# A change to a kernel

A Trainium2 kernel in raw Bass. Each change is traced through the code before it is run; then its result is given, and at the end why.

## The inputs

From the reference program:

~~~python
kernel_name = 'mk_adaln_d2_jaxref_r8_f7e1dc'
~~~

The reference program's inputs, by name, type and shape:

~~~text
L0_attn_hidden_states: float32 [2, 1024, 256]
L0_attn_in_proj_w: float32 [1024, 256]
L0_attn_conv_w: float32 [512, 4]
L0_attn_conv_b: float32 [512]
L0_attn_x_proj_w: float32 [48, 512]
L0_attn_dt_proj_w: float32 [512, 16]
L0_attn_dt_proj_b: float32 [512]
L0_attn_A_log: float32 [512, 16]
L0_attn_D: float32 [512]
L0_attn_out_proj_w: float32 [256, 512]
L0_ffn_router_w: float32 [8, 256]
L0_ffn_gate_w: float32 [8, 688, 256]
L0_ffn_up_w: float32 [8, 688, 256]
L0_ffn_down_w: float32 [8, 256, 688]
L0_c: float32 [2, 256]
L0_wmod: float32 [256, 1536]
L1_attn_Wq: float32 [3, 256, 256]
L1_attn_Wk: float32 [3, 256, 256]
L1_attn_Wv: float32 [3, 256, 256]
L1_attn_fc_w: float32 [256, 256]
L1_attn_fc_b: float32 [256]
L1_ffn_norm1_w: float32 [256]
L1_ffn_norm2_w: float32 [256]
L1_ffn_wq: float32 [256, 2048]
L1_ffn_wk: float32 [256, 512]
L1_ffn_wv: float32 [256, 512]
L1_ffn_wo: float32 [2048, 256]
L1_ffn_gate_w: float32 [256, 8]
L1_ffn_w1: float32 [8, 256, 512]
L1_ffn_w3: float32 [8, 256, 512]
L1_ffn_w2: float32 [8, 512, 256]
L1_c: float32 [2, 256]
L1_wmod: float32 [256, 1536]
~~~

## The kernel

This version passes the check below. Parts that the changes do not touch are left out, as marked.

~~~python
from contextlib import ExitStack, contextmanager
import numpy as np
import concourse.bass as bass
from concourse import mybir
P = 128
F32 = mybir.dt.float32
BF16 = mybir.dt.bfloat16
F32R = mybir.dt.float32r
I32 = mybir.dt.int32
U32 = mybir.dt.uint32
ALU = mybir.AluOpType
ACT = mybir.ActivationFunctionType
AX_X = mybir.AxisListType.X
B, L, D = 2, 1024, 256
NT = B * L // P
TB = L // P
KC = D // P
EPS = 1e-5
DI, NS, DTR, DC = 512, 16, 16, 4
CD = DI // P
EXP = 8
SLOT_TILES = 2 * NT + EXP - 1
# ... lines 23 to 26 left out
class Own:
    def __init__(self, eng, sem):
        self.eng, self.sem, self.base, self.n = eng, sem, 0, 0
    def mark(self, ins):
        ins.then_inc(self.sem, 1)
        self.n += 1
# ... lines 33 to 49 left out
def flat(ap):
    return ap.rearrange("p a b -> p (a b)")
# ... lines 52 to 84 left out
def modulation(nc, g, layer, c_in, wmod, first=None):
    ctx = ExitStack()
    with ctx:
        sb = lambda n, s, d=F32: ctx.enter_context(nc.sbuf_tensor(f"m{layer}_{n}", s, d))
        sem = lambda n: ctx.enter_context(nc.semaphore(f"m{layer}_{n}"))
        cT, sc, w = sb("cT", [P, KC, B]), sb("sc", [P, KC, B]), sb("w", [P, KC, 6 * D])
        sign, size = sb("sign", [P, B, 2, D]), sb("size", [P, B, 2, D])
        s_in, s_silu, s_mm, s_raw = g.mod_sems
        s_own = sem("own")
# ... lines 94 to 97 left out
        def _(sp):
            with nc.allow_non_contiguous_dma(reason="256 values"):
                for b in range(B):
                    for k in range(KC):
                        sp.dma_start(cT[:, k, b:b + 1], c_in[b, k * P:(k + 1) * P].rearrange("(p a) -> p a", a=1)).then_inc(s_in, 16)
            sp.dma_start(w[:, :, :], wmod.rearrange("(k p) n -> p k n", p=P)).then_inc(s_in, 16)
# ... lines 104 to 112 left out
        def _(act):
            act.wait_ge(s_in, (layer + 1) * LOADED)
            act.activation(sc[:, :, :], cT[:, :, :], ACT.Silu).then_inc(s_silu, 1)
            act_sqrt(act, g.nrm, g, 1)
            for b in range(B):
                act.wait_ge(s_mm, layer * B + b + 1)
                act.activation(mod[:, b, :], ps[:, 4 * b:4 * b + 3, :].rearrange("p a n -> p (a n)"),
                               ACT.Copy).then_inc(s_raw, 1)
        @block.tensor
        def _(pe):
            pe.wait_ge(s_silu, layer + 1)
# ... lines 124 to 130 left out
        def _(dve):
# ... lines 132 to 135 left out
            dve.wait_ge(s_raw, (layer + 1) * B)
# ... lines 137 to 147 left out
def mamba(nc, g, w_in, conv_w, conv_b, xproj, dtw, dtb, a_log, dskip, w_out):
    ctx = ExitStack()
    with ctx:
        sb = lambda n, s, d=F32: ctx.enter_context(nc.sbuf_tensor(f"mb_{n}", s, d))
        sem = lambda n: ctx.enter_context(nc.semaphore(f"mb_{n}"))
# ... lines 153 to 164 left out
        xn = bb[:, 0:2, :].rearrange("p a (t d) -> p (a t) d", d=D)
# ... lines 166 to 172 left out
        parts = sb("parts", [96, L], BF16)
        dbx, h = sb("dbx", [P, 2, L]), sb("h", [P, 2, L])
        s_in = sem("in")
        s_own = sem("own")
        s_sel = sem("sel")
        s_pad = sem("pad")
        s_am = sem("am")
        s_xn = sem("xn")
# ... lines 181 to 184 left out
        s_xd, s_parts = sem("xd"), sem("parts")
# ... lines 186 to 192 left out
        s_op, s_res = sem("op"), sem("res")
# ... lines 194 to 197 left out
        def _(sp):
# ... lines 199 to 204 left out
            for dst, src in loads:
                sp.dma_start(dst, src).then_inc(s_in, 16)
            sp.wait_ge(s_in, 16 * len(loads))
        LOADED = 160
        @block.vector
        def _(dve):
# ... lines 211 to 213 left out
            dve.memset(xp[:, :, 0:DC - 1], 0.0).then_inc(s_pad, 1)
            with dve.Fori(0, B) as b, own.turn(b, B, TB + 1 + CD * 2 + 4 + CD + CD * (NS + 1) + TB):
# ... lines 216 to 222 left out
                dve.tensor_tensor(xn, xn, over(modvec(mod, b, SA), TB), ALU.add).then_inc(s_xn, 1)
                for k in range(CD):
                    dve.wait_ge(s_tap, b * CD + k + 1)
                    for tap in range(DC - 1):
                        ins = dve.scalar_tensor_tensor(xc[:, k, :], xp[:, k, tap:tap + L], cw[:, k, tap:tap + 1],
# ... lines 228 to 239 left out
                dve.tensor_tensor(parts[64:96, :], rest, mid[:, :], ALU.subtract).then_inc(s_parts, 1)
# ... lines 241 to 247 left out
                with dve.Fori(0, CD) as k, own.turn(k, CD, NS + 1):
# ... lines 249 to 265 left out
                    dve.tensor_tensor(xk, xk, flat(z[:, ds(k), :]), ALU.mult).then_inc(s_gated, 1)
                for j in range(TB):
                    dve.wait_ge(s_op, b * TB + j + 1)
                    if j:
                        dve.wait_ge(s_res, 1 + b * TB + j)
                    xj = flat(x[:, ds(b * TB + j), :])
                    own(dve.tensor_tensor(h[:, 0, 0:D], ps[:, j, 0:D], modvec(mod, b, GA), ALU.mult))
                    dve.tensor_tensor(xj, xj, h[:, 0, 0:D], ALU.add).then_inc(s_res, 1)
                dve.wait_ge(s_res, 1 + b * TB + TB)
        @block.scalar
        def _(act):
            act.wait_ge(s_in, LOADED)
            act.activation(sel[:, :], sel_f[:, :], ACT.Copy).then_inc(s_sel, 1)
            act.activation(am[:, :, :], am[:, :, :], ACT.Exp).then_inc(s_am, 1)
            act.wait_ge(s_am, 1)
            act.activation(am[:, :, :], am[:, :, :], ACT.Copy, scale=-1.0).then_inc(s_am, 1)
            act.wait_ge(s_am, 2)
            act.wait_ge(s_pad, 1)
            with act.Fori(0, B) as b:
                for q in range(4):
                    act.wait_ge(s_tr, b * 4 + q + 1)
                    act.activation(hT[:, q // 2, (q % 2) * 512:(q % 2) * 512 + 512], ps[:, q, :], ACT.Copy).then_inc(s_hT, 1)
                for e in range(16):
                    act.wait_ge(s_ip, b * 16 + e + 1)
                    c, t = e // 2, e % 2
                    if c < CD:
                        act.activation(xp[:, c, DC - 1 + t * 512:DC - 1 + (t + 1) * 512], ps[:, e % 8, :],
                                       ACT.Copy).then_inc(s_xp, 1)
                    else:
                        act.activation(z[:, c - CD, t * 512:(t + 1) * 512], ps[:, e % 8, :], ACT.Silu).then_inc(s_z, 1)
                    if c < CD and t:
                        act.wait_ge(s_xp, b * 8 + e + 1)
                        act.activation(xc[:, c, :], xp[:, c, DC - 1:], ACT.Identity, bias=cb[:, c:c + 1],
                                       scale=cw[:, c, DC - 1:DC]).then_inc(s_tap, 1)
                for k in range(CD):
                    act.wait_ge(s_conv, b * CD + k + 1)
                    act.activation(xa[:, k, :], xc[:, k, :], ACT.Silu).then_inc(s_xa, 1)
# ... lines 303 to 306 left out
                for k in range(CD):
                    act.wait_ge(s_abs, b * CD + k + 1)
                    act.activation(abs_v[:, k, :], abs_v[:, k, :], ACT.Exp, scale=-1.0).then_inc(s_exp, 1)
# ... lines 310 to 313 left out
                for n in range(0, NS, 2):
                    act.wait_ge(s_bps, b * NS + n + 1)
                    act.activation(bb[:, n, :], pair(n % 4), ACT.Copy).then_inc(s_bb[0], 1)
                for half in s_bb:
                    act.wait_ge(half, (b + 1) * HALF)
                with act.Fori(0, CD) as k:
                    act.wait_ge(s_gated, 1 + b * CD + k)
                    for n in range(NS):
# ... lines 322 to 324 left out
                        act.activation(pair(2 + n % 2), flat(xp[:, ds(k), DC - 1:]), ACT.Exp,
                                       scale=flat(am[:, ds(k), n:n + 1])).then_inc(s_da, 1)
# ... lines 327 to 338 left out
        def _(pe):
            pe.wait_ge(s_in, LOADED)
            pe.wait_ge(s_sel, 1)
            with pe.Fori(0, B) as b:
                pe.wait_ge(s_xn, b + 1)
                pe.wait_ge(s_res, 1 + b * TB)
# ... lines 345 to 381 left out
                with pe.Fori(0, CD) as k:
                    for half in s_bb:
                        pe.wait_ge(half, (b + 1) * HALF)
                    def c_row(n, t, at):
                        pe.wait_ge(s_g, 1 + 2 * at + (t + 1 if n else 0))
                        pe.matmul(ps[:, t, :], sel[:, NS + n:NS + n + 1].to_broadcast([96, P]),
                                  parts[:, t * 512:(t + 1) * 512], start=True, stop=True).then_inc(s_c, 1)
# ... lines 389 to 421 left out
        names = "abc"[:len(shape)]
        return v.rearrange("p (" + " ".join(names) + ") -> p " + " ".join(names), **dict(zip(names[:-1], shape[:-1])))
def spread(ap, n):
    p, d = ap.shape
    return ap.rearrange("p (d a) -> p d a", a=1).to_broadcast([p, d, n])
# ... lines 427 to 434 stand in the diff
        sb = lambda n, s, d=F32: ctx.enter_context(nc.sbuf_tensor(f"e{layer}_{n}", s, d))
        sem = lambda n: g.moe_sems[n]
        x, mod, ps, ident = g.x, g.mod, g.ps, g.ident
        FB = 1 if F <= 512 else 2
        FN = F // FB
# ... lines 440 to 443 left out
        S = SLOT_TILES
        W = D + EXP
        RING = 4
        NG = NT // 4
        ROWS = B * L
        wg, wu = sb("wg", [P, EXP, KC, F]), sb("wu", [P, EXP, KC, F])
        wd = sb("wd", [P, EXP, NF, D])
        xn = sb("xn", [P, NT, W])
        nrm = norm_buffers(sb, f"e{layer}_n")
# ... lines 453 to 459 stand in the diff
        c = Carve(work[:, :])
        xTg = c([2, KC, 4 * P])
        c = Carve(work[:, :])
        xT, hT = c([2, KC * P]), c([2, NF * P])
        hid = sb("hid", [P, 2 * F + 2 * D])
        c = Carve(hid[:, :])
        sg, hh, yo = c([F]), c([F]), c([2, D])
        c = Carve(hid[:, :])
        lg, tk, hot, incl = c([EXP, NT]), c([EXP, NT]), c([2, EXP, NT]), c([EXP, NT])
        posr, slot, hs2, cmp = c([EXP, NT]), c([EXP, NT]), c([2, EXP, NT]), c([EXP, NT])
        wsum = c([2, EXP, NT])
        c = Carve(hid[:, :])
        cmpt, idv, id1, pad = c([S, EXP - 1]), c([2, S]), c([S]), c([S])
# ... lines 473 to 479 stand in the diff
        top, ex, den, prob = sb("top", [P, 2, NT]), sb("ex", [P, NT]), sb("den", [P, NT]), sb("prob", [P, 2, NT])
        slotf, tilef, inf = sb("slotf", [P, 2 * NT]), sb("tilef", [P, 2 * NT]), sb("inf", [P, 2 * NT])
# ... lines 482 to 487 stand in the diff
        warm = sb("warm", [P, 1])
# ... lines 489 to 497 stand in the diff
        s_tr, s_xT, s_lg, s_lgT, s_bt = sem("tr"), sem("xT"), sem("lg"), sem("lgT"), sem("bt")
# ... lines 499 to 505 stand in the diff
        NIN = 2 + (norm_w is not None)
        WPER = 16 * (3 + (FULL < NF))
        @block.sync
        def _(sp):
            sp.dma_start(cst[:, :], g.d["moec"]).then_inc(s_in, 16)
# ... lines 511 to 518 stand in the diff
                sp.dma_start(wd[:, e, 0:FULL, :], down_w[e, 0:FULL * P].rearrange("(c p) d -> p c d", p=P)).then_inc(s_w[e], 16)
                if FULL < NF:
                    sp.dma_start(wd[0:F - FULL * P, e, FULL, :], down_w[e, FULL * P:F]).then_inc(s_w[e], 16)
            weights(0)
            weights(1)
            if hs is None:
                sp.wait_ge(s_xn, 1)
            else:
                sp.wait_ge(s_nrm, NG)
            sp.dma_start(rows[0:ROWS, 0:D].rearrange("(j p) d -> p j d", p=P), xn[:, :, 0:D]).then_inc(s_rows, 16)
# ... lines 529 to 546 stand in the diff
                for b in range(B):
                    v = slice(b * TB, (b + 1) * TB)
                    pool.tensor_tensor(res[:, v, :], hs[:, v, :], over(mod[:, b, GB * D:(GB + 1) * D], TB),
                                       ALU.mult).then_inc(s_pad, 1)
# ... lines 551 to 574 stand in the diff
            for r in range(NG):
                act.wait_ge(s_tr, r + 1)
                if r >= 2:
                    act.wait_ge(s_lg, r - 1)
                if hs is None:
                    act.wait_ge(s_modT, 1)
                for k in range(KC):
                    if hs is None:
                        q = (r // (NG // B)) * 2 * KC + k
                        ins = act.activation(xTg[:, r % 2, k, :], ps[:, 2 * (r % 2) + k, :], ACT.Identity,
                                             bias=modT[:, q + KC:q + KC + 1], scale=modT[:, q:q + 1])
                    else:
                        ins = act.activation(xTg[:, r % 2, k, :], ps[:, 2 * (r % 2) + k, :], ACT.Copy)
                ins.then_inc(s_xT, 1)
                if r >= 1:
                    act.wait_ge(s_lg, r)
                    if r >= 3:
                        act.wait_ge(s_bt, r - 2)
                    act.activation(lgT[:, (r - 1) % 2, :], ps[0:EXP, 4 + (r - 1) % 2, :], ACT.Copy).then_inc(s_lgT, 1)
            act.wait_ge(s_lg, NG)
            act.wait_ge(s_bt, NG - 2)
            act.activation(lgT[:, (NG - 1) % 2, :], ps[0:EXP, 4 + (NG - 1) % 2, :], ACT.Copy).then_inc(s_lgT, 1)
# ... lines 597 to 605 stand in the diff
                    act.wait_ge(s_h, i)
                act.activation(sg.rearrange("p (a n) -> p a n", a=FB), ps[:, 0:FB, 0:FN], ACT.Silu).then_inc(s_sg, 1)
                act.wait_ge(s_thp, i + 1)
                if i >= 2:
                    act.wait_ge(s_y, i - 1)
                for a in range(2):
                    n = HALF if a == 0 else NF - HALF
                    ins = act.activation(hT[:, i % 2, a * HALF * P:(a * HALF + n) * P], ps[:, 4 + a, 0:n * P], ACT.Copy)
                ins.then_inc(s_hts, 1)
        @block.tensor
        def _(pe):
            if hs is None:
                for b in range(B):
# ... lines 619 to 624 left out
            pe.wait_ge(s_in, 16 * NIN)
            def turn(r):
# ... lines 627 to 629 left out
                for k in range(KC):
                    for t in range(4):
                        tr = pe.transpose(ps[:, 2 * (r % 2) + k, t * P:(t + 1) * P],
                                          xn[:, 4 * r + t, k * P:(k + 1) * P], ident[:, :])
                tr.then_inc(s_tr, 1)
            def logits(r):
# ... lines 636 to 638 left out
                for k in range(KC):
                    mm = pe.matmul(ps[0:EXP, 4 + r % 2, :], rw[:, k, :], xTg[:, r % 2, k, :], start=(k == 0), stop=(k == KC - 1))
                mm.then_inc(s_lg, 1)
            def back(r):
                pe.wait_ge(s_lgT, r + 1)
                if r == 0 and hs is None:
                    pe.wait_ge(s_modT, 1)
                for t in range(4):
                    tr = pe.transpose(ps[:, 6, (4 * r + t) * EXP:(4 * r + t + 1) * EXP], lgT[:, r % 2, t * P:(t + 1) * P],
                                      ident[0:EXP, 0:EXP])
# ... lines 649 to 662 left out
            pe.wait_ge(s_v0, 1)
# ... lines 664 to 676 left out
            def gate_up(i, e):
# ... lines 678 to 688 left out
                mm.then_inc(s_gu, 1)
# ... lines 690 to 718 left out
        def _(dve):
# ... lines 720 to 731 left out
            else:
                dve_rstd(dve, own, hs, nrm, g, 1, True)
                dve.wait_ge(s_in, 16 * NIN)
                own.wait()
                for j in range(NT):
                    ins = dve.scalar_tensor_tensor(xn[:, j, 0:D], hs[:, j, :], rstd[:, j:j + 1], nwb[:, :], ALU.mult, ALU.mult)
                    if j % 4 == 3:
                        ins.then_inc(s_nrm, 1)
            dve.wait_ge(s_in, 16 * NIN)
# ... lines 741 to 744 left out
            if hs is None:
                for b in range(B):
                    h = xn[:, b * TB:(b + 1) * TB, 0:D]
                    dve.wait_ge(s_tr, (b + 1) * NG // B)
                    own(dve.tensor_tensor(h, h, over(mod[:, b, CB * D:(CB + 1) * D], TB), ALU.mult))
                    ins = dve.tensor_tensor(h, h, over(mod[:, b, SB * D:(SB + 1) * D], TB), ALU.add)
                ins.then_inc(s_xn, 1)
            col = lambda ap: ap.rearrange("p (e j) -> p e j", e=EXP)
            byj = lambda ap: ap.rearrange("p e j -> p j e")
            dve.wait_ge(s_bt, NG)
            own(dve.tensor_copy(lg, ps[:, 6, 0:P].rearrange("p (j e) -> p e j", e=EXP)))
            for k in range(2):
                own(dve.tensor_reduce(top[:, k, :], byj(lg), AX_X, ALU.max))
                own(dve.tensor_tensor(tk, lg, over(top[:, k, :], EXP), ALU.is_equal))
                own(dve.tensor_tensor(tk, tk, spread(e8, NT), ALU.mult))
                own(dve.tensor_reduce(den[:, :], byj(tk), AX_X, ALU.max))
                own(dve.tensor_tensor(hot[:, k, :, :], spread(e8, NT), over(den[:, :], EXP), ALU.is_equal))
# ... lines 762 to 769 left out
            for k in range(2):
                own.mark(dve.tensor_tensor(wsum[:, k, :, :], hot[:, k, :, :], over(prob[:, k, :], EXP), ALU.mult))
            own.wait()
            if hs is None:
                dve.wait_ge(s_xn, 1)
            dve.tensor_tensor(xn[:, :, D:W], byj(wsum[:, 0, :, :]), byj(wsum[:, 1, :, :]), ALU.add).then_inc(s_wt, 1)
            dve.wait_ge(s_rank, 1)
            own(dve.tensor_tensor_scan(flat(incl), segm, ps[:, 7, P:2 * P], 0.0, ALU.mult, ALU.add))
            own.mark(dve.tensor_tensor(posr, incl, col(ps[:, 7, P:2 * P]), ALU.subtract))
            own(dve.tensor_tensor(cmp, incl[:, :, NT - 1:NT].to_broadcast([P, EXP, NT]), over(row16, EXP), ALU.is_gt))
            own.mark(dve.tensor_tensor(posr, posr, col(ps[:, 7, 0:P]), ALU.add))
            own(dve.tensor_reduce(cnt[:, :], cmp, AX_X, ALU.add))
            own(dve.tensor_tensor_scan(first8[:, 1:EXP], ones[:, 0:EXP - 1], cnt[:, 0:EXP - 1], 0.0, ALU.mult, ALU.add))
            own(dve.scalar_tensor_tensor(slot, spread(first8[:, :], NT), float(P), posr, ALU.mult, ALU.add))
            for k in range(2):
                own.mark(dve.tensor_tensor(hs2[:, k, :, :], hot[:, k, :, :], slot, ALU.mult))
            own.wait()
            for k in range(2):
                own.mark(dve.tensor_reduce(slotf[:, k * NT:(k + 1) * NT], byj(hs2[:, k, :, :]), AX_X, ALU.add))
            own.wait()
            own(dve.tensor_scalar(tilef[:, :], slotf[:, :], 1.0 / P, 0.5 / P - 0.5, ALU.mult, ALU.add))
# ... lines 791 to 797 stand in the diff
            own.wait()
            dve.wait_ge(s_oht, 1)
            for k in range(2):
                own.mark(dve.tensor_tensor(v[:, 1, k * NT:(k + 1) * NT, :], oht[:, k * NT:(k + 1) * NT, :], spread(jcol, S), ALU.mult))
            own.wait()
            for q in range(4):
                dve.tensor_tensor(ohs[:, 8 * q:8 * q + 8, :], over(iota, 8), spread(inf[:, 8 * q:8 * q + 8], P),
                                  ALU.is_equal).then_inc(s_ohs, 1)
            own(dve.tensor_tensor(cmpt, spread(row40, EXP - 1), over(first8[:, 1:EXP], S), ALU.is_ge))
            own(dve.tensor_reduce(texp_f[:, :], cmpt, AX_X, ALU.add))
# ... lines 808 to 818 stand in the diff
            own(dve.tensor_tensor(ohe[:, :, :], over(e8, S), spread(texp_f[:, :], EXP), ALU.is_equal))
            def take_x(i):
                dve.wait_ge(s_xtp, i + 1)
                if i >= 2:
                    dve.wait_ge(s_gu, i - 1)
                dve.tensor_copy(xT[:, i % 2, :], ps[:, 7, 0:D]).then_inc(s_xts, 1)
                dve.wait_ge(s_xin[i % RING], 16 * (i // RING + 1))
                if i > 0:
                    dve.wait_ge(s_ws, i)
                own(dve.tensor_tensor(wsel[:, :], xin[:, i % RING, D:W], ohe[:, i, :], ALU.mult))
# ... lines 829 to 835 stand in the diff
                dve.wait_ge(s_ws, i + 1)
                dve.scalar_tensor_tensor(yo[:, i % 2, :], ps[:, 6, 0:D], wcol[:, i:i + 1], yo[:, i % 2, :],
                                         ALU.mult, ALU.mult).then_inc(s_ys, 1)
            def hidden(i):
                dve.wait_ge(s_sg, i + 1)
                if i > 0:
                    dve.wait_ge(s_thp, i)
                dve.tensor_tensor(hh.rearrange("p (a n) -> p a n", a=FB), sg.rearrange("p (a n) -> p a n", a=FB),
                                  ps[:, 2:2 + FB, 0:FN], ALU.mult).then_inc(s_h, 1)
            take_x(0)
            for i in range(S):
                if i + 1 < S:
                    take_x(i + 1)
                hidden(i)
# ... lines 850 to 855 stand in the diff
    with ctx:
        sb = lambda n, s, d=F32: ctx.enter_context(nc.sbuf_tensor(f"a1_{n}", s, d))
        sem = lambda n: ctx.enter_context(nc.semaphore(f"a1_{n}"))
        x, mod, ps, ident = g.x, g.mod, g.ps, g.ident
        SCALE = 1.0 / float(np.sqrt(np.float32(D)))
        w = {n: sb("w" + n, [P, KC, AH * D]) for n in "qkv"}
# ... lines 862 to 865 left out
        hT = [sb("hT" + half, [P, KC, L], F32R) for half in ("hi", "lo")]
        wh = [sb("w" + half, [P, 3, KC, D], F32R) for half in ("hi", "lo")]
        qT, kT = ([sb(n + half, [P, 2, KC, L], F32R) for half in ("hi", "lo")] for n in ("qT", "kT"))
        v = sb("v", [P, 2, TB, D])
        e = sb("e", [P, 2, L])
        xn = flat(e[:, :, :]).rearrange("p (a b) -> p a b", a=TB)
# ... lines 872 to 874 left out
        eh = [sb("e" + half, [P, RING, L], F32R) for half in ("hi", "lo")]
# ... lines 876 to 879 left out
        s_in, s_own, s_xn = sem("in"), sem("own"), sem("xn")
# ... lines 881 to 886 left out
        s_aT, s_res = sem("aT"), sem("res")
        block = ctx.enter_context(nc.Block())
# ... lines 889 to 891 left out
        def pair(i):
            return flat(ps[:, 2 * i:2 * i + 2, :])
# ... lines 894 to 905 left out
        def _(sp):
            for n, src in (("q", wq), ("k", wk), ("v", wv)):
                sp.dma_start(w[n][:, :, :], src.rearrange("(k p) n -> p k n", p=P)).then_inc(s_in, 16)
            sp.dma_start(fw[:, :, :], fc_w.rearrange("(k p) n -> p k n", p=P)).then_inc(s_in, 16)
            sp.dma_start(fb[:, :], fc_b).then_inc(s_in, 16)
            sp.dma_start(ones[:, :], g.d["ones"][0:1, :]).then_inc(s_in, 16)
            sp.wait_ge(s_in, 96)
        @block.tensor
        def _(pe):
            pe.sem_inc(s_av, 1)
            pe.wait_ge(s_in, 96)
# ... lines 917 to 936 left out
            def unit_free(b, n):
                if n >= 2:
                    pe.wait_ge(s_free, b * UNITS + n - 1)
                    kind, h, i = todo[n - 2]
# ... lines 941 to 965 left out
            with pe.Fori(0, B) as b:
# ... lines 967 to 974 left out
                pe.wait_ge(s_res, 1 + b * TB)
# ... lines 976 to 995 left out
        def _(act):
            act.sem_inc(s_aT, 1)
            act.wait_ge(s_in, 96)
            with act.Fori(0, B) as b:
# ... lines 1000 to 1004 left out
                for q in range(4):
                    act.wait_ge(s_tr, b * 4 + q + 1)
                    act.activation(hT[HI][:, q // 2, (q % 2) * 512:(q % 2) * 512 + 512], ps[:, 4 + q, :], ACT.Copy).then_inc(s_hT, 1)
                for n, (kind, h, i) in enumerate(todo):
                    act.wait_ge(s_unit, b * (UNITS + 1) + n + 1)
                    if kind == "proj":
# ... lines 1011 to 1016 left out
                        act.activation(dst, pair(n % 2), ACT.Copy).then_inc(s_free, 1)
                    else:
# ... lines 1019 to 1027 left out
                        act.activation(eh[HI][:, (h * TB + i) % RING, :], e[:, i % 2, :], ACT.Copy).then_inc(s_eh, 1)
                        if i == 1 and h + 1 < AH:
                            high_weights(h + 1)
                for k in range(KC):
                    act.wait_ge(s_av, 1 + (b + 1) * AH * TB)
                    act.activation(aT[:, k, :], pair(2 + k), ACT.Copy).then_inc(s_aT, 1)
        @block.vector
        def _(dve):
            own = Own(dve, s_own)
            dve.sem_inc(s_res, 1)
            st, mean, var, sd, rstd, t = nrm
            with dve.Fori(0, B) as b, own.turn(b, B, TB + 1 + AH * TB * 4 + TB):
# ... lines 1040 to 1045 left out
                dve.tensor_tensor(xn[:, :, :], xn[:, :, :], over(modvec(mod, b, SA), TB), ALU.add).then_inc(s_xn, 1)
# ... lines 1047 to 1074 left out
                for j in range(TB):
                    dve.wait_ge(s_unit, (b + 1) * (UNITS + 1))
                    if j >= 2:
                        dve.wait_ge(s_res, 1 + b * TB + j - 1)
                    xj = flat(x[:, ds(b * TB + j), :])
                    own(dve.tensor_tensor(t1[:, j % 2, :], ps[:, j // 2, (j % 2) * D:(j % 2 + 1) * D], modvec(mod, b, GA), ALU.mult))
                    dve.tensor_tensor(xj, xj, t1[:, j % 2, :], ALU.add).then_inc(s_res, 1)
                dve.wait_ge(s_res, 1 + b * TB + TB)
        @block.gpsimd
        def _(pool):
            with pool.Fori(0, B) as b:
                def low_weights(h):
                    pool.wait_ge(s_wh, b * AH + h + 1)
                    for i, n in enumerate("qkv"):
                        ins = pool.tensor_tensor(wh[LO][:, i, :, :], w[n][:, :, h * D:(h + 1) * D], wh[HI][:, i, :, :].bitcast(F32),
# ... lines 1090 to 1099 left out
def attn2(nc, g, hs, norm_w, wq, wk, wv, wo):
    ctx = ExitStack()
    with ctx:
        sb = lambda n, s, d=F32: ctx.enter_context(nc.sbuf_tensor(f"a2_{n}", s, d))
        sem = lambda n: ctx.enter_context(nc.semaphore(f"a2_{n}"))
        x, mod, ps, ident = g.x, g.mod, g.ps, g.ident
        SCALE = 1.0 / float(np.sqrt(HD))
# ... lines 1107 to 1120 left out
        xn = e[:, 1, 0:2, :].rearrange("p a (b d) -> p (a b) d", d=D)
# ... lines 1122 to 1173 left out
        ring = [x for x in steps if x[0] in ("turn", "out")]
# ... lines 1175 to 1190 left out
        def _(dve):
            own = Own(dve, s["own"])
            dve.sem_inc(s["hs"], 1)
# ... lines 1194 to 1206 left out
            with dve.Fori(0, B) as b, own.turn(b, B, KV * (REP * TB + TB)):
                for j in range(TB):
                    c = b * TB + j
                    ins = dve.scalar_tensor_tensor(xn[:, j, :], flat(hs[:, ds(c), :]), rstd[:, ds(c)], nwb[:, :], ALU.mult, ALU.mult)
                ins.then_inc(s["xn"], 1)
# ... lines 1212 to 1229 left out
                def body(kv, follows):
# ... lines 1231 to 1249 left out
                    for what, i, h in steps:
# ... lines 1251 to 1276 left out
                        elif what == "out":
                            hj = flat(hs[:, ds(b * TB + i), :])
                            dve.wait_ge(s["wo"], it * TB + i + 1)
                            dve.tensor_tensor(hj, ps[:, bank[what, i, h], 0:D], hj, ALU.add).then_inc(s["hs"], 1)
# ... lines 1281 to 1284 left out
        def _(pool):
            with pool.Fori(0, B) as b:
                def add(it, i):
                    pool.wait_ge(s["rot"], it * NPROJ + i + 1)
                    pool.tensor_tensor(r1[:, i % 2, :], r1[:, i % 2, :], r2[:, i % 2, :], ALU.add).then_inc(s["sum"], 1)
# ... lines 1290 to 1314 left out
        def _(act):
# ... lines 1316 to 1318 left out
            with act.Fori(0, B) as b:
                def high_weights(it, c):
                    at = (slice(None), slice(None), slice(c * WPIECE, (c + 1) * WPIECE))
                    act.wait_ge(s["w"], (it + 1) * 48)
                    act.activation(wh[HI][at], w_s[at], ACT.Copy).then_inc(s["whigh"], 1)
                for c in range(WPIECES):
                    high_weights(b * KV, c)
                for q in range(4):
                    act.wait_ge(s["tr"], b * 4 + q + 1)
                    act.activation(hT[HI][:, q // 2, (q % 2) * 512:(q % 2) * 512 + 512], ps[:, q, :], ACT.Copy).then_inc(s["hT"], 1)
                def high(it, i):
                    act.wait_ge(s["sum"], it * NPROJ + i + 1)
                    act.activation(qT[HI][:, i, :] if i < REP else kT[HI][:, :], r1[:, i % 2, :], ACT.Copy).then_inc(s["high"], 1)
                for i in range(NPROJ):
                    high(b * KV, i)
                def body(kv, follows):
                    it = b * KV + kv
                    act.wait_ge(s["unit"], it * UNITS + NPROJ + 1)
                    act.activation(flat(v[HI][:, :, :]), pair(NPROJ % 2), ACT.Copy).then_inc(s["v"], 1)
                    def exponentials(i, h):
# ... lines 1339 to 1343 left out
                        act.activation(e[:, i % 2, h, 0:(i + 1) * P], pair(n % 2, (i + 1) * P), ACT.Exp, bias=nb[:, q:q + 1],
                                       scale=SCALE, accum_out=sm[:, q:q + 1]).then_inc(s["e"], 1)
                    for what, i, h in act_steps:
# ... lines 1347 to 1352 left out
                        elif what == "turn":
                            k = i * (i + 1) // 2 + h
                            act.wait_ge(s["tp"], it * BLOCKS + k + 1)
                            act.activation(eT[HI][:, k % 3, :], ps[:, bank[what, i, h], :], ACT.Copy).then_inc(s["eT"], 1)
                        elif what == "value" and h == i:
# ... lines 1358 to 1360 left out
                            act.activation(ao[:, i % 2, :, :].rearrange("p a b -> p (a b)"), ps[:, 6, :], ACT.Copy).then_inc(s["ao"], 1)
                key_heads(act, b, body)
        @block.tensor
        def _(pe):
            pe.wait_ge(s["cst"], 1)
            with pe.Fori(0, B) as b:
                pe.wait_ge(s["xn"], b + 1)
                pe.wait_ge(s["hs"], 1 + b * KV * TB)
# ... lines 1369 to 1398 left out
                def body(kv, follows):
# ... lines 1400 to 1421 left out
                    def ring_free(r):
                        if r == 0:
                            pe.wait_ge(s["hs"], 1 + it * TB)
                        if r >= 3:
# ... lines 1426 to 1428 left out
                            else:
                                pe.wait_ge(s["hs"], 1 + it * TB + i + 1)
# ... lines 1431 to 1471 left out
def program(nc, d, out):
    g = Shared()
    ctx = ExitStack()
    with ctx:
# ... lines 1476 to 1479 left out
        g.s_var, g.s_sd = (ctx.enter_context(nc.semaphore(n)) for n in ("var", "sd"))
        g.s_io = ctx.enter_context(nc.semaphore("io"))
        g.mod_sems = [ctx.enter_context(nc.semaphore(f"mod_{n}")) for n in ("in", "silu", "mm", "raw")]
        g.moe_sems = {n: ctx.enter_context(nc.semaphore(f"moe_{n}")) for n in MOE_SEMS}
# ... lines 1484 to 1496 left out
        with hsctx:
            hs = hsctx.enter_context(nc.sbuf_tensor("hs", [P, NT, D], F32))
            attn2(nc, g, hs, d["n1"], d["wq"], d["wk"], d["wv"], d["wo"])
            moe(nc, g, 1, 512, d["router1"], d["g1"], d["u1"], d["d1"], hs, d["n2"], out)
def kernel(**inputs):
    import concourse.bacc as _bacc
    from concourse.bass_utils import run_bass_kernel_spmd as _run
    a = {k: np.asarray(v) for k, v in inputs.items()}
    T = np.ascontiguousarray
    chunked = lambda v: T(v.reshape(CD, P).T)
    xp = a["L0_attn_x_proj_w"]
    host = {
        "hidden": T(a["L0_attn_hidden_states"].reshape(B * L, D)),
        "ident": np.eye(P, dtype=np.float32),
        "sel": np.tile(np.eye(32, dtype=np.float32), (3, 1)),
        "c0": T(a["L0_c"]), "wmod0": T(a["L0_wmod"]), "c1": T(a["L1_c"]), "wmod1": T(a["L1_wmod"]),
        "w_in": T(a["L0_attn_in_proj_w"].T), "conv_w": T(a["L0_attn_conv_w"]), "conv_b": chunked(a["L0_attn_conv_b"]),
        "xproj": T(np.concatenate([xp[DTR:], xp[:DTR]], 0).T), "dtw": T(a["L0_attn_dt_proj_w"].T),
# ... lines 1515 to 1517 left out
    k = np.arange
    row16 = (k(NT) * P).astype(np.float32)
    row16[0] = -1
    wide = lambda v: T(np.broadcast_to(v.reshape(1, -1).astype(np.float32), (P, v.size)))
    freq = np.float32(1.0) / np.power(np.float32(1e6), k(0, HD, 2, dtype=np.float32) / np.float32(HD))
    ang = (k(L, dtype=np.float32)[:, None] * freq[None, :]).T
    host.update({
        "cos": np.concatenate([np.cos(ang), np.cos(ang)], 0).astype(np.float32),
        "sin": np.concatenate([np.sin(ang), -np.sin(ang)], 0).astype(np.float32),
        "mask": np.where(k(P)[None, :] > k(P)[:, None], np.float32(-3e38), np.float32(0)).astype(np.float32),
        "ones": np.ones((P, P), np.float32),
# ... lines 1529 to 1535 stand in the diff
        "n1": T(a["L1_ffn_norm1_w"]), "n2": T(a["L1_ffn_norm2_w"]),
        "wq": T(a["L1_ffn_wq"]), "wk": T(a["L1_ffn_wk"]), "wv": T(a["L1_ffn_wv"]), "wo": T(a["L1_ffn_wo"]),
        "q1": T(a["L1_attn_Wq"].transpose(2, 0, 1).reshape(D, AH * D)),
        "k1": T(a["L1_attn_Wk"].transpose(2, 0, 1).reshape(D, AH * D)),
        "v1": T(a["L1_attn_Wv"].transpose(2, 0, 1).reshape(D, AH * D)),
        "fcw": T(a["L1_attn_fc_w"].T), "fcb": T(a["L1_attn_fc_b"].reshape(1, D)),
    })
    nc = _bacc.Bacc("TRN2", target_bir_lowering=False, num_devices=1)
    d = {k: nc.dram_tensor(f"in_{k}", v.shape, mybir.dt.from_np(v.dtype), kind="ExternalInput").ap() for k, v in host.items()}
    out = nc.dram_tensor("out_x", (B * L, D), F32, kind="ExternalOutput").ap()
    program(nc, d, out)
    r = _run(nc, [{f"in_{k}": v for k, v in host.items()}], core_ids=[0])
    return r.results[0]["out_x"].reshape(B, L, D)
~~~

## The check

Each version is built for the chip and then run in the instruction-level simulator with its race detector on. The run must end, and the outputs must be finite and agree with the reference within bounds. A version can fail by a data race, a semaphore race, a deadlock, NaN or inf, wrong values, a read of memory that it has not written, or a refusal by the build. The simulator fills memory that was never written with NaN and refuses most reads of bytes that still belong to an earlier tile. The race detector takes semaphore waits and drains, with what follows from them, as order. Queue order serves between TensorE's matmuls and transposes, except in the row-tile case below; on another engine it does not order a compute instruction's write after an earlier compute instruction's read, whatever the distance. It also counts as data races, when nothing orders them, two engines on one PSUM bank and 32-partition quadrant, reads included; two matmuls from different row tiles of one tiling mode into one bank and quadrant; and two Pool instructions in which different Q7 cores both read or both write the same 16 partitions, the cores being counted from each operand's start partition. A wait on an engine's compute instruction covers its earlier compute instructions. Most reads of SBUF or PSUM bytes last written under another tensor's name are refused, padding included.

## Change 1, to the kernel above

~~~diff
--- before.py
+++ after.py
@@ -427,8 +427,8 @@
 MOE_SEMS = ("in", "acc", "rows", "pad", "own", "nrm", "xn", "wt", "cols", "modT", "res", "tr", "xT", "lg", "lgT",
             "bt", "exd", "ex", "m", "rank", "oht", "v0", "ohs", "id", "ids", "texp", "xtp", "xts", "ws", "gu",
             "sg", "h", "thp", "hts", "y", "ys", "end",
-            *(f"w{e}" for e in range(EXP)))
-MOE_CONST = 4 * P + SLOT_TILES + EXP + 2 * NT + 2
+            *(f"w{e}" for e in range(EXP)), *(f"part{r}" for r in range(4)), "sum")
+MOE_CONST = 4 * P + 2 * SLOT_TILES + EXP + 2 * NT + 2
 def moe(nc, g, layer, F, router, gate_w, up_w, down_w, hs=None, norm_w=None, out=None):
     ctx = ExitStack()
     with ctx:
@@ -453,7 +453,7 @@
         cst = sb("cst", [P, MOE_CONST])
         c = Carve(cst[:, :])
         tri, ones, segm, iota = c([P]), c([P]), c([P]), c([P])
-        row40, e8, row16, jcol, p1, padrow = c([S]), c([EXP]), c([NT]), c([NT]), c([1]), c([1])
+        row40, e8, row16, jcol, p1, padrow = c([S]), c([EXP]), c([NT]), c([NT]), c([2]), c([S])
         trib = sb("trib", [P, 2, P], BF16)
         rw = sb("rw", [P, KC, EXP])
         work = sb("work", [P, max(2 * (KC + NF) * P, 2 * KC * 4 * P)])
@@ -473,7 +473,7 @@
         xin = sb("xin", [P, RING, W])
         lgT = xin[0:EXP, :, :].rearrange("p a b -> p (a b)")[:, 0:2 * 4 * P].rearrange("p (a b) -> p a b", a=2)
         m = sb("m", [P, EXP, NT], BF16)
-        scr = x[:, :, :].rearrange("p a b -> p (a b)") if hs is None else sb("scr", [P, NT * D])[:, :]
+        scr = flat(xn[:, :, :]) if hs is None else sb("scr", [P, NT * D])[:, :]
         c = Carve(scr)
         ohs, oht = c([2 * NT, P], BF16), c([2 * NT, S], BF16)
         v = c([2, 2 * NT, S], BF16)
@@ -482,6 +482,7 @@
         cnt, first8 = sb("cnt", [P, EXP]), sb("first8", [P, EXP])
         ohe = sb("ohe", [P, S, EXP])
         texp_f, texp = sb("texp_f", [P, S]), sb("texp", [P, S], I32)
+        sids = sb("sids", [P, S], U32)
         idf, ids, isb = sb("idf", [P, S]), sb("ids", [P, S], U32), sb("isb", [P, S])
         wsel, wcol = sb("wsel", [P, EXP]), sb("wcol", [P, S])
         gbd = sb("gbd", [P, D])
@@ -489,9 +490,10 @@
         modT = sb("modT", [P, 4 * KC]) if hs is None else None
         nwb = sb("nwb", [P, D]) if norm_w is not None else None
         res = scr.rearrange("p (a b) -> p a b", a=NT)
-        rows = nc.dram_tensor(f"e{layer}_rows", [ROWS + P, W], F32, kind="Internal").ap()
-        acc = nc.dram_tensor(f"e{layer}_acc", [ROWS + P, D], F32, kind="Internal").ap()
-        s_in, s_acc, s_rows, s_pad = sem("in"), sem("acc"), sem("rows"), sem("pad")
+        rows = nc.dram_tensor(f"e{layer}_rows", [ROWS, W], F32, kind="Internal").ap()
+        parts = nc.dram_tensor(f"e{layer}_parts", [2 * ROWS + S * P, D], F32, kind="Internal").ap()
+        both = wg[:, :, :, :].rearrange("p a b c -> p (a b c)")[:, 0:NT * 2 * D].rearrange("p (j k d) -> p j k d", j=NT, k=2)
+        s_in, s_rows, s_pad = sem("in"), sem("rows"), sem("pad")
         s_w = [sem(f"w{e}") for e in range(EXP)]
         s_own, s_nrm, s_xn, s_wt = sem("own"), sem("nrm"), sem("xn"), sem("wt")
         s_cols, s_modT, s_res = sem("cols"), sem("modT"), sem("res")
@@ -499,7 +501,8 @@
         s_exd, s_ex, s_m, s_rank = sem("exd"), sem("ex"), sem("m"), sem("rank")
         s_oht, s_v0, s_ohs, s_id, s_ids, s_texp = sem("oht"), sem("v0"), sem("ohs"), sem("id"), sem("ids"), sem("texp")
         s_xin = [ctx.enter_context(nc.semaphore(f"e{layer}_xin{r}")) for r in range(RING)]
-        s_add = ctx.enter_context(nc.semaphore(f"e{layer}_add"))
+        s_part, s_sum = [sem(f"part{r}") for r in range(NG)], sem("sum")
+        s_put = [ctx.enter_context(nc.semaphore(f"e{layer}_put{q}")) for q in range(2)]
         s_xtp, s_xts, s_ws, s_gu, s_sg, s_h = sem("xtp"), sem("xts"), sem("ws"), sem("gu"), sem("sg"), sem("h")
         s_thp, s_hts, s_y, s_ys, s_end = sem("thp"), sem("hts"), sem("y"), sem("ys"), sem("end")
         block = ctx.enter_context(nc.Block())
@@ -511,8 +514,6 @@
             sp.dma_start(rw[:, :, :], router.rearrange("(k p) e -> p k e", p=P)).then_inc(s_in, 16)
             if norm_w is not None:
                 sp.dma_start(nwb[:, :], norm_w.rearrange("(a n) -> a n", a=1).to_broadcast([P, D])).then_inc(s_in, 16)
-            if hs is None:
-                sp.dma_start(acc[0:ROWS, :].rearrange("(j p) d -> p j d", p=P), x[:, :, :]).then_inc(s_acc, 16)
             def weights(e):
                 sp.dma_start(wg[:, e, :, :], gate_w[e].rearrange("(k p) f -> p k f", p=P)).then_inc(s_w[e], 16)
                 sp.dma_start(wu[:, e, :, :], up_w[e].rearrange("(k p) f -> p k f", p=P)).then_inc(s_w[e], 16)
@@ -529,18 +530,20 @@
             sp.wait_ge(s_wt, 1)
             with nc.allow_non_contiguous_dma(reason="8 weights of a token"):
                 sp.dma_start(rows[0:ROWS, D:W].rearrange("(j p) d -> p j d", p=P), xn[:, :, D:W]).then_inc(s_rows, 16)
-            sp.dma_start(rows[ROWS:ROWS + P, :], xn[:, 0, :]).then_inc(s_rows, 16)
             for e in range(2, EXP):
                 weights(e)
-                if e == 3 and hs is not None:
-                    sp.wait_ge(s_res, 1)
-                    sp.dma_start(acc[0:ROWS, :].rearrange("(j p) d -> p j d", p=P), x[:, :, :]).then_inc(s_acc, 16)
-            sp.wait_ge(s_add, 16 * S)
-            if out is None:
-                sp.dma_start(x[:, :, :], acc[0:ROWS, :].rearrange("(j p) d -> p j d", p=P)).then_inc(s_end, 16)
-            else:
-                sp.dma_start(out, acc[0:ROWS, :]).then_inc(s_end, 16)
-            sp.wait_ge(s_end, 16)
+            sp.wait_ge(s_gu, S)
+            sp.wait_ge(s_put[0], 16 * ((S + 1) // 2))
+            sp.wait_ge(s_put[1], 16 * (S // 2))
+            for r in range(NG):
+                sp.dma_start(both[:, 4 * r:4 * r + 4, :, :],
+                             parts[4 * r * 2 * P:(4 * r + 4) * 2 * P, :].rearrange("(j p k) d -> p j k d", p=P, k=2)).then_inc(s_part[r], 16)
+            if out is not None:
+                for r in range(NG):
+                    sp.wait_ge(s_sum, r + 1)
+                    sp.dma_start(out[4 * r * P:(4 * r + 4) * P, :].rearrange("(j p) d -> p j d", p=P),
+                                 x[:, 4 * r:4 * r + 4, :]).then_inc(s_end, 16)
+                sp.wait_ge(s_end, 16 * NG)
         @block.gpsimd
         def _(pool):
             if hs is not None:
@@ -551,24 +554,21 @@
                     pool.wait_ge(s_pad, b + 1)
                     ins = pool.tensor_tensor(x[:, v, :], x[:, v, :], res[:, v, :], ALU.add)
                 ins.then_inc(s_res, 1)
-            pool.wait_ge(s_rows, 16 * 3)
+            pool.wait_ge(s_rows, 16 * 2)
             pool.wait_ge(s_ids, 1)
             def gather(i):
                 pool.indirect_dma_start(xin[:, i % RING, :], None, rows[:, :],
                                         bass.IndirectOffsetOnAxis(ap=ids[:, i:i + 1], axis=0)).then_inc(s_xin[i % RING], 16)
             for i in range(RING):
                 gather(i)
-            pool.wait_ge(s_acc, 16)
             for i in range(S):
                 if i + RING < S:
                     pool.wait_ge(s_xtp, i + 1)
                     pool.wait_ge(s_ws, i + 1)
                     gather(i + RING)
                 pool.wait_ge(s_ys, i + 1)
-                if i > 0:
-                    pool.wait_ge(s_add, 16 * i)
-                pool.indirect_dma_start(acc[:, :], bass.IndirectOffsetOnAxis(ap=ids[:, i:i + 1], axis=0),
-                                        yo[:, i % 2, :], None, compute_op=ALU.add).then_inc(s_add, 16)
+                pool.indirect_dma_start(parts[:, :], bass.IndirectOffsetOnAxis(ap=sids[:, i:i + 1], axis=0),
+                                        yo[:, i % 2, :], None).then_inc(s_put[i % 2], 16)
         @block.scalar
         def _(act):
             act_sqrt(act, nrm, g, 1)
@@ -597,9 +597,10 @@
             act.wait_ge(s_exd, 1)
             act.activation(ex[:, :], ex[:, :], ACT.Exp).then_inc(s_ex, 1)
             act.wait_ge(s_in, 16 * NIN)
-            act.activation(warm[:, :], p1, ACT.Silu)
+            act.activation(warm[:, :], p1[:, 0:1], ACT.Silu)
             act.wait_ge(s_oht, 1)
-            act.activation(v[:, 0, :, :], oht[:, :, :], ACT.Copy, scale=p1).then_inc(s_v0, 1)
+            act.activation(v[:, 0, 0:NT, :], oht[:, 0:NT, :], ACT.Copy, scale=p1[:, 0:1])
+            act.activation(v[:, 0, NT:2 * NT, :], oht[:, NT:2 * NT, :], ACT.Copy, scale=p1[:, 1:2]).then_inc(s_v0, 1)
             for i in range(S):
                 act.wait_ge(s_gu, i + 1)
                 if i > 0:
@@ -791,7 +792,7 @@
             own(dve.tensor_scalar(tilef[:, :], tilef[:, :], 12582912.0, -12582912.0, ALU.add, ALU.add))
             own.mark(dve.scalar_tensor_tensor(inf[:, :], tilef[:, :], -float(P), slotf[:, :], ALU.mult, ALU.add))
             if hs is None:
-                dve.wait_ge(s_acc, 16)
+                dve.wait_ge(s_rows, 16 * 2)
             else:
                 dve.wait_ge(s_res, 1)
             dve.tensor_tensor(oht[:, :, :], over(row40, 2 * NT), spread(tilef[:, :], S), ALU.is_equal).then_inc(s_oht, 1)
@@ -808,11 +809,15 @@
             dve.tensor_copy(texp[:, :], texp_f[:, :]).then_inc(s_texp, 1)
             dve.wait_ge(s_id, 1)
             own(dve.tensor_copy(flat(idv), ps[:, 0, 0:2 * S]))
-            own(dve.scalar_tensor_tensor(id1, idv[:, 1, :], float(P), idv[:, 0, :], ALU.mult, ALU.add))
-            own(dve.tensor_scalar(pad, id1, 0.0, padrow, ALU.is_equal, ALU.mult))
+            own(dve.scalar_tensor_tensor(id1, idv[:, 1, :], float(2 * P), idv[:, 0, :], ALU.mult, ALU.add))
+            own(dve.scalar_tensor_tensor(pad, id1, 0.0, padrow, ALU.is_equal, ALU.mult))
             own(dve.scalar_tensor_tensor(idf[:, :], id1, -1.0, pad, ALU.add, ALU.add))
-            dve.tensor_copy(ids[:, :], idf[:, :]).then_inc(s_ids, 1)
-            own.mark(dve.tensor_scalar(isb[:, :], idf[:, :], float(L), None, ALU.is_ge))
+            own.mark(dve.tensor_copy(sids[:, :], idf[:, :]))
+            own(dve.tensor_scalar(isb[:, :], idf[:, :], 0.5, -0.25, ALU.mult, ALU.add))
+            own(dve.tensor_scalar(isb[:, :], isb[:, :], 12582912.0, -12582912.0, ALU.add, ALU.add))
+            dve.tensor_scalar(ids[:, :], isb[:, :], float(ROWS - 1), None, ALU.min).then_inc(s_ids, 1)
+            dve.wait_ge(s_ids, 1)
+            own.mark(dve.tensor_scalar(isb[:, :], idf[:, :], float(2 * L), None, ALU.is_ge))
             dve.wait_ge(s_texp, 1)
             own.mark(dve.tensor_scalar(texp_f[:, :], texp_f[:, :], -1.0, float(EXP), ALU.mult, ALU.add))
             own.wait()
@@ -829,7 +834,7 @@
                 dve.tensor_reduce(wcol[:, i:i + 1], wsel[:, :], AX_X, ALU.add).then_inc(s_ws, 1)
             def take_y(i):
                 if i >= 2:
-                    dve.wait_ge(s_add, 16 * (i - 1))
+                    dve.wait_ge(s_put[i % 2], 16 * (i // 2))
                 own(dve.scalar_tensor_tensor(yo[:, i % 2, :], gbd[:, :], isb[:, i:i + 1], mod[:, 0, GB * D:(GB + 1) * D],
                                              ALU.mult, ALU.add))
                 dve.wait_ge(s_y, i + 1)
@@ -850,6 +855,11 @@
                 if i > 0:
                     take_y(i - 1)
             take_y(S - 1)
+            for r in range(NG):
+                four = slice(4 * r, 4 * r + 4)
+                dve.wait_ge(s_part[r], 16)
+                own(dve.tensor_tensor(x[:, four, :], x[:, four, :], both[:, four, 0, :], ALU.add))
+                dve.tensor_tensor(x[:, four, :], x[:, four, :], both[:, four, 1, :], ALU.add).then_inc(s_sum, 1)
     g.norms += 1
 def attn1(nc, g, wq, wk, wv, fc_w, fc_b):
     ctx = ExitStack()
@@ -1529,7 +1539,7 @@
         "moec": np.concatenate([
             (k(P)[:, None] < k(P)[None, :]).astype(np.float32), np.ones((P, P), np.float32),
             wide(k(P) % NT > 0), wide(k(P)), wide(k(SLOT_TILES)), wide(EXP - k(EXP)), wide(row16), wide(k(NT)),
-            (k(P) + 1).astype(np.float32).reshape(P, 1), (B * L + 1 + k(P)).astype(np.float32).reshape(P, 1)], 1),
+            (2 * k(P)[:, None] + np.array([[1, 2]])).astype(np.float32), (2 * B * L + 1 + k(P)[:, None] + P * k(SLOT_TILES)[None, :]).astype(np.float32)], 1),
         "router0": T(a["L0_ffn_router_w"].T), "g0": T(a["L0_ffn_gate_w"].transpose(0, 2, 1)),
         "u0": T(a["L0_ffn_up_w"].transpose(0, 2, 1)), "d0": T(a["L0_ffn_down_w"].transpose(0, 2, 1)),
         "router1": T(a["L1_ffn_gate_w"]), "g1": T(a["L1_ffn_w1"]), "u1": T(a["L1_ffn_w3"]), "d1": T(a["L1_ffn_w2"]),
~~~

### Trace

1. The hunks, in order.
- `MOE_SEMS` gains `part0..3` and `sum`; `MOE_CONST` grows by 39.
- `p1` becomes `c([2])`, `padrow` becomes `c([S])`.
- Layer 0: `scr` becomes `flat(xn)`, so `ohs`, `oht`, `v` and `res` lie over `xn`.
- New `sids` [P, S] U32.
- `rows` loses the pad tile; `acc` gives way to DRAM `parts` [2·2048 + 39·128, 256]; `both` is a view over `wg`.
- `s_add` and `s_acc` give way to `s_put[0..1]`, `s_part`, `s_sum`.
- SP: the `acc` loads and the pad-row store go; a tail loads `both` and stores `x`.
- Pool: the `s_rows` wait becomes 32; the scatter-add becomes a plain scatter by `sids`, and the waits on `s_acc` and `s_add` go.
- ACT: `v[:, 0]` is written in two halves.
- DVE: the wait before `oht` moves to `s_rows`; new index arithmetic; the `take_y` wait; the final sums.
- Host: the new `p1` and `padrow` columns.

2. Constants and views. NT = 16, S = 39, NG = 4. The carve needs 512 + 39 + 8 + 16 + 16 + 2 + 39 = 632. `MOE_CONST` = 512 + 78 + 8 + 32 + 2 = 632, and the host builds the same columns. `both` needs 16·2·256 = 8192 floats of `wg`, which holds 8·2·F; F = 512 gives exactly 8192. F of layer 0 stands in left-out lines. `scr` in layer 0 holds 16·264·4 = 16896 bytes; `ohs`, `oht` and `v` take 8192 + 2496 + 4992 = 15680, which fits. `res` is read only under `hs is not None`, where `scr` is unchanged.

3. Is `xn` overwritten while still read in layer 0? The first write into it is `oht`, behind `dve.wait_ge(s_rows, 16 * 2)`. Two stores now increment `s_rows`, so 32 means both have read `xn`. The PE transposes of `xn` were waited for by `dve.wait_ge(s_tr, (b + 1) * NG // B)`, which reaches 4. DVE's own write `xn[:, :, D:W]` is ordered through `s_wt`, the second store and `s_rows`. ACT writes `v[:, 0]` after `s_oht`; `ohs` follows further `own` waits. All bytes stay under the name `xn`.

4. Index arithmetic. For token (j, p) and choice k, `idv[:, 0]` = 2p + 1 + k ≤ 256, an integer that BF16 holds exactly in `v`, and `idv[:, 1]` = j. `id1` = 256j + 2p + 1 + k, `idf` = 2t + k with t = 128j + p. The load view `(j p k) d` from row 1024r gives row 256j + 2p + k, which agrees. For `ids`: 0.5·idf − 0.25 is t − 0.25 or t + 0.25, and both round to t. An empty slot has `id1` = 0, so `idf` = 4096 + p + 128i, at most 9087, inside the 9088 rows and unique per DMA; its `ids` is clamped to 2047, a written row. A repeated source row is allowed by the Trainium skill, "DMA: Bandwidth & Descriptors". The batch flag `idf >= 2048` equals t ≥ 1024. All 4096 rows that the tail reads are written, one per token and choice.

5. DVE neighbours. `sids` is only marked, but `s_ids` sits on a later DVE instruction, and a wait covers earlier ones, so Pool's `wait_ge(s_ids, 1)` orders it. The last write of `isb` follows the read of `isb` by the `ids` instruction behind `dve.wait_ge(s_ids, 1)`. The two ACT halves write disjoint parts of `v`, and `s_v0` sits on the second. `ids` goes to U32 from whole values in fp32, all below 2^24.

6. Are the scatters ordered against `yo`? `take_y(2)` waits `s_put[0] >= 16` (scatter 0), `take_y(3)` waits `s_put[1] >= 16` (scatter 1), `take_y(20)` waits 160 (scatter 18 is the tenth even one), `take_y(38)` waits 304 (scatter 36). Scatter i is issued after `s_ys >= i + 1`, which follows the wait for scatter i − 2. One DMA is in flight per semaphore, so each value has a single meaning. Two scatters in flight write different rows of `parts`, so the dropped `s_add` wait guarded nothing that remains shared. The SP totals are 20·16 = 320 and 19·16 = 304, matching 20 even and 19 odd scatters.

7. The dropped `pool.wait_ge(s_acc, 16)` and the layer 1 `sp.wait_ge(s_res, 1)` ordered `x` against `acc`. Now DVE adds into `x`. Pool's residual write is covered by `dve.wait_ge(s_res, 1)` before `oht`. In layer 0 nothing else in this block writes `x` in the printed lines.

8. Is `wg` free when `both` is loaded? PE's reads end at `s_gu` = 39, which SP waits for. The earlier DMA writes of `wg` remain. `both` covers floats 0..8191: with F = 512 that is all eight experts, 1024 floats each. SP issues `weights(2..7)` and never waits on `s_w`. A DMA on the same queue is not ordered behind an earlier one, as "DMA: Bandwidth & Descriptors" states, so order must come through PE's waits on `s_w[e]` in `gate_up`, then `s_gu`. Those lines are left out. `texp` counts the `first8[1..7]` at or below i. The sum of `cnt` is at most 39 and `cnt` of expert 7 is at least 1, since `row16[0] = -1`, so `first8[7]` ≤ 38 and tile 38 is expert 7. Because every expert has at least one tile, each e in 0..7 occurs as `texp` on some tile. The passing code must wait for the weights of each expert it reads, all of `wg[:, e]` being read by PE before `s_gu` reaches 39. Write, PE read and `sp.wait_ge(s_gu, S)` form a chain for every expert.

9. The tail. Each `s_part[r]` gets one DMA of 16; DVE waits on it, adds k = 0 under `own`, then k = 1 with `s_sum`. Layer 1: SP stores group r after `s_sum >= r + 1` and waits `s_end >= 64`, the full count of four stores. No cycle appears: `s_put` needs `s_ys`, which needs only the main loop. In layer 0 no one waits on `s_sum` or `s_end`; the last DVE add to `x` and the next phase's reads are separated only by the block's end. How `g.moe_sems` are reset between layers stands in left-out lines, and how a block ends is in no line of the kernel; the new names use the same `sem` as the old, and `s_put` is per layer as `s_add` was. Five shared semaphores and one per layer are added.

10. Weighing. No printed line shows a fault: counts, indices and aliases close. The riskiest new access is the load of `both` over `wg`, closed by `sp.wait_ge(s_gu, S)` with the two `s_put` waits for `parts`; next is `oht` over `xn`, closed by `dve.wait_ge(s_rows, 16 * 2)`. Open points are F of layer 0 and the block's end, both unprinted. The forecast is a pass.

Verdict before the run: it passes the check (chance of passing: 72 in 100).

### Result

The version passed the check. It also gave the right result on a Trainium2 chip.

## Why change 1 passed

A near version failed with a data race:

~~~text
RaceCondition: Single-core race (core 0)
WRITE(e0_parts) without proper synchronization with prior op WRITE(e0_parts) that updates e0_put0 to 304, but this WRITE only waited on e0_put0 >= 288. Both are SDMA packets (numbered per (queue, engine) ring, over the whole run, in the order their producers registered them): prior is packet #75 on SWDGE queue 0 (qPoolDynamic) engine 8; current is packet #76 on SWDGE queue 0 (qPoolDynamic) engine 8: same ring (engine 8), but no packet from #75 up to (not including) #76 carries DMB or WB, and a bit on the later packet itself orders nothing before it. Remedy: DMB or WB on the earlier packet (or  [cut]
[cut]
~~~

From that version to this one (the hunks that bear on the fault; 3 others are left out):

~~~diff
--- before.py
+++ after.py
@@ -429,5 +429,5 @@
             "sg", "h", "thp", "hts", "y", "ys", "end",
             *(f"w{e}" for e in range(EXP)), *(f"part{r}" for r in range(4)), "sum")
-MOE_CONST = 4 * P + SLOT_TILES + EXP + 2 * NT + 3
+MOE_CONST = 4 * P + 2 * SLOT_TILES + EXP + 2 * NT + 2
 def moe(nc, g, layer, F, router, gate_w, up_w, down_w, hs=None, norm_w=None, out=None):
     ctx = ExitStack()
@@ -454,5 +454,5 @@
         c = Carve(cst[:, :])
         tri, ones, segm, iota = c([P]), c([P]), c([P]), c([P])
-        row40, e8, row16, jcol, p1, padrow = c([S]), c([EXP]), c([NT]), c([NT]), c([2]), c([1])
+        row40, e8, row16, jcol, p1, padrow = c([S]), c([EXP]), c([NT]), c([NT]), c([2]), c([S])
         trib = sb("trib", [P, 2, P], BF16)
         rw = sb("rw", [P, KC, EXP])
@@ -491,6 +491,6 @@
         nwb = sb("nwb", [P, D]) if norm_w is not None else None
         res = scr.rearrange("p (a b) -> p a b", a=NT)
-        rows = nc.dram_tensor(f"e{layer}_rows", [ROWS + P, W], F32, kind="Internal").ap()
-        parts = nc.dram_tensor(f"e{layer}_parts", [2 * ROWS + P, D], F32, kind="Internal").ap()
+        rows = nc.dram_tensor(f"e{layer}_rows", [ROWS, W], F32, kind="Internal").ap()
+        parts = nc.dram_tensor(f"e{layer}_parts", [2 * ROWS + S * P, D], F32, kind="Internal").ap()
         both = wg[:, :, :, :].rearrange("p a b c -> p (a b c)")[:, 0:NT * 2 * D].rearrange("p (j k d) -> p j k d", j=NT, k=2)
         s_in, s_rows, s_pad = sem("in"), sem("rows"), sem("pad")
@@ -812,10 +811,10 @@
             own(dve.tensor_copy(flat(idv), ps[:, 0, 0:2 * S]))
             own(dve.scalar_tensor_tensor(id1, idv[:, 1, :], float(2 * P), idv[:, 0, :], ALU.mult, ALU.add))
-            own(dve.tensor_scalar(pad, id1, 0.0, padrow, ALU.is_equal, ALU.mult))
+            own(dve.scalar_tensor_tensor(pad, id1, 0.0, padrow, ALU.is_equal, ALU.mult))
             own(dve.scalar_tensor_tensor(idf[:, :], id1, -1.0, pad, ALU.add, ALU.add))
             own.mark(dve.tensor_copy(sids[:, :], idf[:, :]))
             own(dve.tensor_scalar(isb[:, :], idf[:, :], 0.5, -0.25, ALU.mult, ALU.add))
             own(dve.tensor_scalar(isb[:, :], isb[:, :], 12582912.0, -12582912.0, ALU.add, ALU.add))
-            dve.tensor_copy(ids[:, :], isb[:, :]).then_inc(s_ids, 1)
+            dve.tensor_scalar(ids[:, :], isb[:, :], float(ROWS - 1), None, ALU.min).then_inc(s_ids, 1)
             dve.wait_ge(s_ids, 1)
             own.mark(dve.tensor_scalar(isb[:, :], idf[:, :], float(2 * L), None, ALU.is_ge))
@@ -1541,5 +1540,5 @@
             (k(P)[:, None] < k(P)[None, :]).astype(np.float32), np.ones((P, P), np.float32),
             wide(k(P) % NT > 0), wide(k(P)), wide(k(SLOT_TILES)), wide(EXP - k(EXP)), wide(row16), wide(k(NT)),
-            (2 * k(P)[:, None] + np.array([[1, 2]])).astype(np.float32), (2 * B * L + 1 + k(P)).astype(np.float32).reshape(P, 1)], 1),
+            (2 * k(P)[:, None] + np.array([[1, 2]])).astype(np.float32), (2 * B * L + 1 + k(P)[:, None] + P * k(SLOT_TILES)[None, :]).astype(np.float32)], 1),
         "router0": T(a["L0_ffn_router_w"].T), "g0": T(a["L0_ffn_gate_w"].transpose(0, 2, 1)),
         "u0": T(a["L0_ffn_up_w"].transpose(0, 2, 1)), "d0": T(a["L0_ffn_down_w"].transpose(0, 2, 1)),
~~~

The riskiest removal is `pool.wait_ge(s_add, 16 * i)`, which ordered every scatter behind the one before it. What remains, `dve.wait_ge(s_put[i % 2], 16 * (i // 2))` in `take_y(i)`, orders scatter i only behind scatter i − 2 and earlier, so neighbouring scatters overlap and must write disjoint rows of `parts`. Filled slots get the unique row 2t + k. Empty slots get 4096 + p + 128i from the `padrow` column with `P * k(SLOT_TILES)[None, :]`, applied by `scalar_tensor_tensor(pad, id1, 0.0, padrow, ...)`; the largest is 9087, inside `[2 * ROWS + S * P, D]` = 9088 rows.

In the near version `padrow` is `c([1])`, so every tile sends its empty slots to the same rows 4096 + p. Its message names two writes of `e0_parts`: the earlier raises `e0_put0` to 304, the nineteenth even scatter (36), and the later is ordered only behind 288, likely scatter 37. The passing kernel shared its pad rows too, protected by the `s_add` wait.

The rule stands in the Trainium skill, "DMA: Bandwidth & Descriptors": two DMAs on one engine and queue are not ordered, only the completion semaphore orders them. The message agrees, and also names barrier bits, which that page leaves to the descriptor generators.

The trace in hindsight. Steps 4 and 6 decided it: step 4 derived the per-tile pad rows 4096 + p + 128i, and step 6 used them to clear the dropped `s_add` wait. Step 10 ranked `both` over `wg` as the riskiest access, while the near version failed on the pad rows of `parts`.

Step 8 rested on left-out lines, PE's waits on `s_w` in `gate_up`; steps 2 and 9 left F of layer 0, the reset of `g.moe_sems` and the block's end open. The result settles these for the checked inputs: `both` fits in `wg` in layer 0, and the detector found no race there or at the block's end.

To carry over. When a change drops the wait that serialises indirect scatters so that two are in flight, check that their destination rows are disjoint across DMAs, including the dummy rows that empty slots write.
